# A change to a kernel

A Trainium2 kernel in Tile. Each change is traced through the code before it is run; then its result is given, and at the end why.

## The inputs

From the reference program:

~~~python
kernel_name = 'mk_xattn_seq_d2_seqx_r4_242e9b'
~~~

The reference program's inputs, by name, type and shape:

~~~text
x: float32 [2, 1024, 256]
ctx_1024: float32 [2, 64, 256]
mask_BxS2_ik0: int32 [2, 64]
L0_xattn_sa_ln_g: float32 [256]
L0_xattn_sa_ln_b: float32 [256]
L0_xattn_sa_in_w: float32 [768, 256]
L0_xattn_sa_in_b: float32 [768]
L0_xattn_sa_out_w: float32 [256, 256]
L0_xattn_sa_out_b: float32 [256]
L0_xattn_ca_q_ln_g: float32 [256]
L0_xattn_ca_q_ln_b: float32 [256]
L0_xattn_ca_kv_ln_g: float32 [256]
L0_xattn_ca_kv_ln_b: float32 [256]
L0_xattn_ca_in_w: float32 [768, 256]
L0_xattn_ca_in_b: float32 [768]
L0_xattn_ca_out_w: float32 [256, 256]
L0_xattn_ca_out_b: float32 [256]
L0_xattn_moe_ln_g: float32 [256]
L0_xattn_moe_ln_b: float32 [256]
L0_xattn_router_w: float32 [8, 256]
L0_xattn_router_b: float32 [8]
L0_xattn_e_fc1_w: float32 [8, 1024, 256]
L0_xattn_e_fc1_b: float32 [8, 1024]
L0_xattn_e_fc2_w: float32 [8, 256, 1024]
L0_xattn_e_fc2_b: float32 [8, 256]
L1_xattn_ln0_w: float32 [256]
L1_xattn_ln0_b: float32 [256]
L1_xattn_qkv_w: float32 [768, 256]
L1_xattn_sa_proj_w: float32 [256, 256]
L1_xattn_ln1_w: float32 [256]
L1_xattn_ln1_b: float32 [256]
L1_xattn_q_w: float32 [256, 256]
L1_xattn_k_w: float32 [256, 256]
L1_xattn_v_w: float32 [256, 256]
L1_xattn_ca_proj_w: float32 [256, 256]
L1_xattn_ln2_w: float32 [256]
L1_xattn_ln2_b: float32 [256]
L1_xattn_fc1_w: float32 [1024, 256]
L1_xattn_fc1_b: float32 [1024]
L1_xattn_fc2_w: float32 [256, 1024]
L1_xattn_fc2_b: float32 [256]
~~~

## The kernel

This version passes the check below. Parts that the changes do not touch are left out, as marked.

~~~python
import math
from contextlib import ExitStack
import concourse.bass as bass
import concourse.tile as tile
from concourse import mybir
from concourse.masks import make_identity
from concourse._compat import with_exitstack
F32 = mybir.dt.float32
F32R = mybir.dt.float32r
I32 = mybir.dt.int32
U32 = mybir.dt.uint32
AF = mybir.ActivationFunctionType
ALU = mybir.AluOpType
AX = mybir.AxisListType
PSUM = bass.MemoryType.PSUM
ENG = mybir.EngineType
P = 128
B, S, D, H, DH = 2, 1024, 256, 16, 16
SK = 64
E, DFF = 8, 1024
NT = B * S // P
TB = S // P
SCALE = 0.25
EPS = 1e-5
GUESS = 0x5F3759DF
LEAD = 10
CELL = 3.3
RATE = (1.05, 1.0)
VW = 18
# ... lines 30 to 42 stand in the diff
M_TOK, M_E0, M_G0, M_G1 = range(4)
WIDE = D + 4
LNS = ["sa", "cq", "ckv", "moe", "ln0", "ln1", "ln2"]
C_LN = {n: 4 * i for i, n in enumerate(LNS)}
C_Q = [28 + 8 * i for i in range(4)]
C_K = [32 + 8 * i for i in range(4)]
C_LOW = 136
C_IOTA = 60
C_BASE = 68
C_TOK = 76
C_FILL = 92
C_SLOT = 100
C_TILE = 123
C_RB = 131
C_VB = 132
# ... lines 58 to 65 stand in the diff
R_CROSS = 2
W_O, W_V, W_Q, W_K = 0, 512, 1024, 1536
NSELF = 2048
X_Q, NCROSS = 512, 1024
X_K, X_V, NCTX = 0, 512, 1024
W_B1, W_1, W_2, W_B2 = 0, 8, 2056, 4104
NFF = 4360
class Task:
    def __init__(self, steps, cost, first=-99, last=None, mark=None, after=(), rank=0, light=False):
        self.steps, self.left, self.first, self.light = steps, cost, first, light
        self.soft, self.last = last is None, 9999 if last is None else last
        self.mark, self.after, self.rank = mark, after, rank
class Stream:
    def __init__(self, rate):
        self.tasks, self.made, self.rate = [], set(), rate
    def add(self, steps, cost, **k):
        self.tasks.append(Task(steps, cost, **k))
    def advance(self, t, cell=0):
        cost, wait = next(t.steps, None), None
        done = False
        if isinstance(cost, tuple):
            cost, wait, *done = cost
        t.pause = wait
        if cost is None:
            self.tasks.remove(t)
            self.made.add(t.mark)
        elif cost <= 0.0:
            t.first = max(t.first, cell + max(1, math.ceil(-cost / CELL)))
        else:
            t.left -= cost
            if wait is not None:
                t.first = max(t.first, cell + max(1, math.ceil(wait / CELL)))
            if done:
                self.tasks.remove(t)
                self.made.add(t.mark)
        return cost
    def steady(self, cell, most):
        spent = 0.0
        for t in sorted((t for t in self.tasks if t.light), key=lambda t: -t.rank):
            if spent < most and t.first <= cell and self.made.issuperset(t.after):
                spent += max(0.0, self.advance(t, cell) or 0.0)
        return spent
    def step(self, cell, heavy=False):
        while True:
            able = [
                t for t in self.tasks
                if t.first <= cell and self.made.issuperset(t.after) and not (heavy and t.light)
            ]
            if not able:
                return None
            cost = self.advance(min(able, key=lambda t: (t.last, -t.rank)), cell)
            if cost and cost > 0.0:
                return cost
    def pace(self, cell):
        most, cost = self.rate, 0.0
        for t in sorted((t for t in self.tasks if not t.soft), key=lambda t: t.last):
            cost += max(0.0, t.left)
            most = max(most, cost / max(1, t.last - cell))
        return most
    def until(self, mark):
        for t in [t for t in self.tasks if t.mark == mark]:
            for m in t.after:
                self.until(m)
            while t in self.tasks:
                self.advance(t)
        assert mark in self.made, mark
    def rest(self, later, cell, mark=None):
        now, ready = 0.0, {t: (t.first - cell) * CELL for t in self.tasks}
        while (self.tasks or later) and (mark is None or mark not in self.made):
            for c in sorted(later):
                if (c - cell) * CELL <= now:
                    for go in later.pop(c):
                        go()
            tasks = [t for t in self.tasks if self.made.issuperset(t.after)]
            able = [t for t in tasks if ready.get(t, 0.0) <= now]
            if able:
                t = max(able, key=lambda t: (t.rank, -ready.get(t, 0.0)))
                cost = self.advance(t)
                if cost is not None:
                    now += max(0.0, cost)
# ... lines 146 to 166 left out
):
# ... lines 168 to 170 left out
    small = ctx.enter_context(tc.tile_pool(name="small", bufs=2))
# ... lines 172 to 176 left out
    free = list(range(8))
# ... lines 178 to 183 left out
    cols = const.tile([P, NCOL], F32, name="cols")
# ... lines 185 to 188 left out
        of, n, tag = (cross_w, NCROSS, "wc") if i % 2 else (self_w, NSELF, "ws")
# ... lines 190 to 203 left out
    mask_i = small.tile([P, B * SK], I32, tag="xn", name="mask_i", bufs=6)
    mask_f = const.tile([P, B * SK], F32, name="mask_f")
    nc.sync.dma_start(out=mask_i, in_=mask_in.to_broadcast([P, B * SK]))
# ... lines 207 to 215 left out
    eps, both = eps_both[:, 0:1], eps_both[:, 1:2]
    nc.vector.memset(both, 0.0)
    for j in range(4):
        nc.vector.memset(both[32 * j : 32 * j + 2, :], 1.0)
# ... lines 220 to 233 left out
    def context_places(layer, pool):
        kbds[layer] = pool.tile([P, 2, B, 2, SK], F32, name=f"kbd{layer}")
        vbds[layer] = pool.tile([P, B, H // 2, 32], F32, name=f"vbd{layer}")
# ... lines 237 to 239 left out
    def choose(layer):
# ... lines 241 to 245 left out
        for b, t in enumerate(chosen[1]):
            row = mask_f[:, b * SK : (b + 1) * SK].unsqueeze(1).to_broadcast([P, 2, SK])
            for g in range(2):
                to, of = (z[:, g, :].rearrange("p (u k) -> p u k", k=SK) for z in (t, drawn))
                nc.vector.scalar_tensor_tensor(
                    to, row, cols[:, C_ONE : C_ONE + 1], of, ALU.mult, ALU.add
# ... lines 252 to 261 left out
    def inverse_roots(rs, var, tag, pool, engine):
# ... lines 263 to 267 left out
        engine.tensor_scalar(
            rs.bitcast(I32), v.bitcast(I32), -0.5, float(GUESS), ALU.mult, ALU.add
        )
        for _ in range(3):
            engine.tensor_tensor(r, rs, rs, ALU.mult)
            engine.tensor_tensor(r, r, v, ALU.mult)
            engine.tensor_scalar(r, r, -0.5, 1.5, ALU.mult, ALU.add)
            engine.tensor_tensor(rs, rs, r, ALU.mult)
# ... lines 276 to 287 left out
    def center(src, pair, held, tag, pool=small):
        mv, rs = held
        xns = []
        for t in pair:
            xn = pool.tile([P, D], F32, tag="xn", name=f"xn_{tag}{t}", bufs=6)
            nc.vector.tensor_scalar(
                xn, src(t), mv[:, t, 0:1], rs[:, t : t + 1], ALU.subtract, ALU.mult
# ... lines 295 to 384 left out
    k_parts = tc.dram_tile([2 * B * 2, 2, P, S], F32, name="k_parts")
    q_parts = tc.dram_tile([2 * B * 2 * 2, 2, P, 512], F32, name="q_parts")
# ... lines 387 to 408 left out
    def divide(dst, by):
        helper().tensor_tensor(dst, dst, by, ALU.mult)
    def make_heads(pool, layer):
        KS = [pool.tile([P, S], F32R, name=f"KS{layer}{i}") for i in range(NK)]
# ... lines 413 to 417 left out
    def self_attention(layer, tail, heads, arrive, extra, when_ready, beside=None):
# ... lines 419 to 447 left out
        ncell = 64 * B
# ... lines 449 to 454 left out
        def x_turned(b):
            xT[b] = vpool.tile([P, 2, S], F32, tag="xT", name=f"xT_{names}{b}", bufs=1)
            return xT[b]
        held = []
# ... lines 459 to 577 left out
        def first_group(g, ws):
# ... lines 579 to 595 left out
            for blk in range(2):
# ... lines 597 to 601 left out
                nc.vector.scalar_tensor_tensor(
                    KS[g][:, at], hi, cols[:, C_LOW : C_LOW + 1], whole,
                    ALU.mult, ALU.add,
# ... lines 605 to 631 left out
        def finish(h, cell):
# ... lines 633 to 635 left out
            if layer == 0 and h >= 8 * B - 2:
# ... lines 637 to 650 left out
                by = opool.tile([P, 512], F32, tag="by", name=f"by_{names}{h}", bufs=1)
# ... lines 652 to 660 left out
        def side_by_side(parts, dst):
# ... lines 662 to 690 left out
            nc.vector.tensor_tensor(dst, dst, by, ALU.mult)
# ... lines 692 to 694 left out
        def project(b, qh, after=()):
# ... lines 696 to 702 left out
        def score(kind, cell, j):
# ... lines 704 to 720 left out
            products.append((both[r, :].bitcast(F32R).to_broadcast([32, P]), QB[h][r, :]))
# ... lines 722 to 934 left out
    def context_load(layer, pool):
        w = pool.tile([P, NCTX], F32, tag="cq", name=f"w_ctx{layer}")
        nc.sync.dma_start(out=w, in_=ctx_w[layer])
        c = pool.tile([P, B, D], F32, tag="cx", name=f"ctx{layer}")
# ... lines 939 to 943 left out
    def context_task(layer, w, c, pool):
        att = 2 * layer + 1
        kbd, vbd = kbds[layer], vbds[layer]
        kv = pool.tile([P, 2, B * P], F32, tag="p1", name=f"kvT{layer}", bufs=4)
        def src(t):
            return c[:, t, :]
        if layer == 0:
            held = yield from statistics(src, B, "kv")
            xns = center(src, range(B), held, "kv")
# ... lines 953 to 955 left out
        else:
            i, tp = turned([src(t) for t in range(B)])
# ... lines 958 to 962 left out
        pk = pk[:, : 2 * B * SK].rearrange("p (g b k) -> p g b k", g=2, b=B)
        for g in range(2):
            for k in range(2):
                nc.tensor.matmul(
                    pk[:, g],
                    lhsT=w[:, X_K + k * D + g * P : X_K + k * D + (g + 1) * P],
                    rhs=kv[:, k, :].rearrange("p (b c) -> p b c", b=B)[:, :, :SK],
# ... lines 970 to 983 left out
        pv = pv.rearrange("p (b d) -> p b d", b=B)
        for b in range(B):
# ... lines 986 to 994 left out
        for u in range(2):
            half = slice(SK * u, SK * (u + 1))
            for b in range(B):
# ... lines 998 to 1008 left out
        held = {}
# ... lines 1010 to 1014 left out
        before = [(m, n - 1) for m in ("cross", "asked")] if n > 0 else ["context"]
# ... lines 1016 to 1049 left out
    def weigh(layer, b, pool, w, name, held):
# ... lines 1051 to 1133 left out
            su = pool.tile([P, 512], F32, tag="by", name=f"su_{name}{g}", bufs=2)
# ... lines 1135 to 1150 left out
            by = pool.tile([P, 512], F32, tag="by", name=f"by_{name}{g}", bufs=2)
            pairs[g] = n, by
            spread_out(n, by)
        def divided(g):
            helper().tensor_tensor(q[:, g, :], q[:, g, :], pairs[g][1], ALU.mult)
# ... lines 1156 to 1180 left out
        def division(g):
# ... lines 1182 to 1190 left out
            nc.vector.tensor_tensor(q[:, g, :], q[:, g, :], p, ALU.mult)
            free.append(i)
        held.update(division=None if whole else division)
# ... lines 1194 to 1252 left out
    results = tc.dram_tile([2 * B * S + 1024 * NJOB, D], F32, name="results")
# ... lines 1254 to 1268 left out
    def dispatch_task(unit, pool, counted):
# ... lines 1270 to 1274 left out
        for t in range(4):
            if t == 2 and maxima[0]:
                yield 0.0
            helper().tensor_scalar(
                xd[:, t, :D], src(t), mv[:, t, 0:1], rs[:, t : t + 1], ALU.subtract, ALU.mult
# ... lines 1280 to 1310 left out
        for k in range(2):
# ... lines 1312 to 1314 left out
            nc.vector.tensor_tensor(hot, hot, desc_b, ALU.mult)
# ... lines 1316 to 1319 left out
            if k == 0:
                nc.vector.scalar_tensor_tensor(lg, hot, -3.0e38, lg, ALU.mult, ALU.add)
                nc.vector.tensor_scalar(
                    xd[:, :, D + M_E0], first, -1.0, float(E), ALU.mult, ALU.add
# ... lines 1324 to 1327 left out
        before = small.tile([P, E, 4], F32, tag="before", name=f"before_{name}")
        nc.vector.tensor_tensor(chosen, h0, h1, ALU.add)
        nc.vector.tensor_tensor_scan(
# ... lines 1331 to 1334 left out
            ALU.mult,
# ... lines 1336 to 1354 left out
        nc.scalar.activation(ga[:, 1, :], ga[:, 1, :], AF.Exp)
        place = small.tile([P, E, 4], F32, tag="place", name=f"place_{name}")
        nc.vector.tensor_tensor(
            place,
            pk.rearrange("p (e t) -> p e t", e=E),
            cols[:, C_BASE : C_BASE + E].unsqueeze(2).to_broadcast([P, E, 4]),
            ALU.add,
        )
        free.append(i)
        nc.vector.tensor_scalar(ga[:, 0, :], ga[:, 1, :], 1.0, None, ALU.add)
        nc.vector.reciprocal(ga[:, 0, :], ga[:, 0, :])
        nc.vector.tensor_copy(xd[:, :, D + M_G0], ga[:, 0, :])
        nc.vector.tensor_tensor(xd[:, :, D + M_G1], ga[:, 1, :], ga[:, 0, :], ALU.mult)
        nc.vector.tensor_copy(xd[:, :, D + M_TOK], cols[:, C_TOK + 4 * unit : C_TOK + 4 * unit + 4])
        yield 0.6
        yield -1.5
        at = small.tile([P, 2, 4], U32, tag="at", name=f"at_{name}")
        for k in range(2):
            mine = small.tile([P, 4, E], F32, tag="mine", name=f"mine_{name}{k}")
            nc.vector.tensor_tensor(mine, hots[k], place.rearrange("p e t -> p t e"), ALU.mult)
            nc.vector.tensor_reduce(at[:, k, :], mine, AX.X, ALU.max)
            yield -0.5
        counted()
        for t in range(4):
            for k in range(2):
                apart(
                    "sorted",
                    nc.gpsimd.indirect_dma_start(
                        out=sorted_rows[:, :],
                        out_offset=bass.IndirectOffsetOnAxis(ap=at[:, k, t : t + 1], axis=0),
                        in_=xd[:, t, :],
                        in_offset=None,
                    ),
                )
            yield -2.0
    def expert_tiles(name, least):
        i, pn = bank()
        nc.tensor.matmul(pn[:, :E], lhsT=ones, rhs=inside, start=True, stop=True)
        got = []
        for n, more in enumerate(least):
            count = small.tile([P, E], F32, tag="count", name=f"count_{name}{n}")
            nc.vector.tensor_scalar(count, pn[:, :E], more, None, ALU.add)
            has = small.tile([P, E, E], F32, tag="has", name=f"has_{name}{n}", bufs=1)
            nc.vector.tensor_tensor(
                has,
                count.unsqueeze(2).to_broadcast([P, E, E]),
                cols[:, C_TILE : C_TILE + E].unsqueeze(1).to_broadcast([P, E, E]),
                ALU.is_gt,
            )
            nt = const.tile([P, E], F32, name=f"nt_{name}{n}")
            nc.vector.tensor_reduce(nt, has, AX.X, ALU.add)
            got.append(nt)
        free.append(i)
        return got
    FULL, OVER, ANY = -255.0, -128.0, 0.0
    class Places:
        def make(self, pool, name, n, had, caps, last):
            m = len(caps) * E
            if last:
                n += NSHIFT
            shape = [P, n, m]
            begin = pool.tile([P, m + 1], F32, tag="begin", name=f"begin_{name}", bufs=1)
            end = pool.tile([P, m], F32, tag="end", name=f"end_{name}", bufs=1)
            if had is None:
                nc.vector.memset(begin[:, :E], 0.0)
            else:
                nc.vector.tensor_copy(begin[:, :E], had)
            for i, cap in enumerate(caps[:-1]):
                nc.vector.tensor_tensor(
                    begin[:, E * (i + 1) : E * (i + 2)], cap, begin[:, E * i : E * (i + 1)], ALU.max
                )
            nc.vector.memset(begin[:, m:], 0.0)
            nc.vector.tensor_copy(end[:, : m - E], begin[:, E:m])
            nc.vector.tensor_copy(end[:, m - E :], caps[-1])
            yield -0.9
            upto = pool.tile([P, m], F32, tag="ntu", name=f"ntu_{name}", bufs=1)
            nc.vector.tensor_tensor(upto, end, begin[:, :m], ALU.subtract)
            nc.vector.tensor_tensor_scan(upto, ones[:, :m], upto, 0.0, ALU.mult, ALU.add)
            nc.vector.tensor_tensor(end, end, begin[:, 1:], ALU.subtract)
            over = pool.tile(shape, F32, tag="over", name=f"over_{name}", bufs=1)
# ... lines 1435 to 1446 stand in the diff
                )
            nc.vector.tensor_tensor(
                over, number.unsqueeze(2).to_broadcast(shape), upto.unsqueeze(1).to_broadcast(shape),
                ALU.is_ge,
            )
# ... lines 1452 to 1462 stand in the diff
            nc.vector.tensor_copy(self.at[:, 0, :], row)
            yield -0.9
            nc.vector.tensor_tensor(over, over, end.unsqueeze(1).to_broadcast(shape), ALU.mult)
            nc.vector.tensor_reduce(row, over, AX.X, ALU.add)
            nc.vector.tensor_tensor(row, number, row, ALU.subtract)
            yield -0.9
            nc.vector.tensor_scalar(row, row, begin[:, 0:1], 256.0, ALU.add, ALU.mult)
            nc.vector.scalar_tensor_tensor(
                row, self.who, float(PART), row, ALU.mult, ALU.add
            )
            nc.vector.tensor_scalar(row, row, float(NROWS - 256), None, ALU.min)
            nc.vector.tensor_copy(self.at[:, 1, :], row)
            yield -0.9
            if last:
                rest = more[:, 1:2]
                nc.vector.scalar_tensor_tensor(
                    rest, upto[:, m - 1 :], -float(NEVEN - NBIG), upto[:, 2 * E - 1 : 2 * E],
                    ALU.add, ALU.max,
                )
                nc.vector.scalar_tensor_tensor(
                    rest, late, -float(NSHIFT), rest, ALU.mult, ALU.add
                )
                nc.vector.tensor_scalar(
                    rest, rest, -float(NBIG - NFULL[-1]), 0.0, ALU.add, ALU.max
                )
                nc.vector.tensor_copy(self.more, more)
                return
            self.tiles = const.tile([P, E], F32, name=f"tiles_{name}")
            nc.vector.tensor_scalar(upto, upto, float(n), None, ALU.min)
            nc.vector.tensor_copy(end, upto)
            nc.vector.tensor_tensor(end[:, 1:], end[:, 1:], upto[:, : m - 1], ALU.subtract)
            nc.vector.tensor_tensor(self.tiles, end[:, :E], end[:, E:], ALU.add)
            if had is not None:
                nc.vector.tensor_tensor(self.tiles, self.tiles, had, ALU.add)
    class Mixture:
        def __init__(self, slotw, epool):
            self.slotw, self.epool = slotw, epool
            self.caps = []
            self.spare = const.tile([P, W_2], F32, name="spare")
            self.w, self.done, self.ready = ({}, {}), [0, 0], (set(), set())
            self.xs = {}
            self.places, self.ends = [], []
            self.turned = self.nrows = 0
            self.end = NEVEN
            self.held = NMID
            self.next = None
        def place(self, s):
            s, _, _ = self.job(s)
            if s >= NSLOT:
                return self.places[-1], s - NSLOT + NMID - NFULL[-1]
            g = next(g for g, end in enumerate(self.ends) if s < end)
            return self.places[g], s - (self.ends[g - 1] if g else 0) + NSHIFT * (s >= NMID)
        def job(self, s):
            if s >= NSLOT + NSHIFT:
                return s - NSLOT - NSHIFT + NBIG, P, 1
            return s, 0, 1 if NBIG <= s < NEVEN else 2
        def number(self, s, i, top, engine=ENG.SP):
            places, n = self.place(s)
            return nc.values_load(
                places.at[0:1, i, n : n + 1],
                engines=[engine],
                min_val=0,
                max_val=top,
                skip_runtime_bounds_check_because="made from counts that add up to 4096",
            )
        def fetch_rows(self, s, xs):
            _, lo, n = self.job(s)
            row = self.number(s, 1, NROWS - 256)
            rows = sorted_rows[bass.ds(row, 256), :].rearrange("(c p) n -> p c n", p=P)
            nc.sync.dma_start(out=xs[:, :n], in_=rows[:, lo // P : lo // P + n])
        def fetch_weights(self, s, half, w):
            n = NFF - W_2 if half else W_2
            e = self.number(s, 0, E - 1)
            of = ff_w[bass.ds(e, 1)].rearrange("o p n -> (o p) n")
            for lo, hi in ((0, n // 2), (n // 2, n)):
                nc.sync.dma_start(out=w[:, lo:hi], in_=of[:, W_2 * half + lo : W_2 * half + hi])
        def load_rows(self, s):
            if s == 0:
                xs = const.tile([P, 2, WIDE], F32, name="xs_0")
            else:
# ... lines 1543 to 1553 left out
        def load(self, most=NSLOT):
# ... lines 1555 to 1576 left out
        def turn(self, s, xs=None, xT=None):
# ... lines 1578 to 1594 left out
            nc.vector.tensor_scalar(
                other, xs[:, :, D + M_E0], places.who[:, n : n + 1], None, ALU.not_equal
            )
            to = small.tile([P, 2], U32, tag="to", name=f"to_{s}", bufs=4)[:, :nh]
            tof = small.tile([P, 2], F32, tag="tof", name=f"tof_{s}")[:, :nh]
            nc.vector.scalar_tensor_tensor(
                tof, other, float(B * S), xs[:, :, D + M_TOK], ALU.mult, ALU.add
            )
            none = small.tile([P, 2], F32, tag="none", name=f"none_{s}")[:, :nh]
            nc.vector.tensor_scalar(
                none, xs[:, :, D + M_E0], 0.0, 1024.0 * s, ALU.is_lt, ALU.mult
# ... lines 1606 to 1609 left out
            nc.vector.tensor_tensor(gate, gate, other, ALU.mult)
# ... lines 1611 to 1636 left out
        def second(self, s, h1, to, gate, steps=1, w=None):
# ... lines 1638 to 1641 left out
            for h in range(nh):
                nc.vector.tensor_scalar(
                    b2[:, h, :], w[:, W_B2 - W_2 : W_B2 - W_2 + D], gate[:, h : h + 1], None, ALU.mult
                )
            for h in range(nh):
# ... lines 1647 to 1658 left out
                nc.vector.scalar_tensor_tensor(
                    ys[:, h, :], py, gate[:, h : h + 1], b2[:, h, :], ALU.mult, ALU.add
# ... lines 1661 to 1674 left out
        def find(self, units):
            last = units == len(NFULL)
            had = self.places[-1].tiles if self.places else None
            end = NSLOT if last else NFULL[units]
# ... lines 1679 to 1693 left out
        def rows(self, units):
            self.nrows = NSLOT if units == len(NFULL) else NFULL[units]
# ... lines 1696 to 1723 left out
        def extra(self, n, top, jobs, weights, rows):
            used = nc.values_load(
                self.places[-1].more[0:1, n : n + 1], min_val=0, max_val=top,
# ... lines 1727 to 1745 left out
        def more_first(self):
            self.extra(0, 1, range(NSLOT, NSLOT + NSHIFT), NMID, NMID + 1)
            self.held = NSLOT
            self.load()
        def others(self):
            jobs = [*range(NSLOT + NSHIFT, NJOB), *range(NEVEN, NSLOT)]
            self.extra(1, NSLOT, jobs, NEVEN - 1, NEVEN - 1)
    def load_results(y, n):
        for k in range(2):
            r = k * B * S + 2 * n * P
# ... lines 1756 to 1801 left out
    def prepare():
        given = mask_i.bitcast(F32)
        nc.vector.tensor_copy(given, mask_i)
        nc.vector.tensor_scalar(mask_f.bitcast(F32R), given, -1.0, 40000.0, ALU.add, ALU.mult)
        nc.vector.tensor_scalar(desc, cols[:, C_IOTA : C_IOTA + E], -1.0, float(E), ALU.mult, ALU.add)
    def block(layer, tail, heads=None, beside=None):
# ... lines 1808 to 1890 left out
    slots = ExitStack()
# ... lines 1892 to 1901 left out
    slotw.append(slots.enter_context(tc.tile_pool(name="slotw", bufs=2, side="right")))
# ... lines 1903 to 1913 left out
    for s in range(NFULL[-1]):
        units = next(u for u in range(4) if s < NFULL[u])
# ... lines 1916 to 1919 left out
    with ExitStack() as passing:
# ... lines 1921 to 1924 left out
        stream.rest(later, 64 * B + 2)
# ... lines 1926 to 1930 left out
    for _ in mixture.run(NFULL[-1], NMID):
        pass
    mixture.more_first()
    def beside(begin, begin_scores, next_heads):
        both = Stream(0.0)
        both.add(begin(), 30.0, mark="headed", rank=50)
        both.add(begin_scores(), 10.0, mark="begun", rank=50, after=["headed"])
        both.add(next_heads(), 5.2, mark="next", rank=40, after=["headed"])
        both.add(mixture.run(NMID, NEVEN), 79.0, mark="slots")
        both.rest({}, 0)
# ... lines 1941 to 1943 left out
    with ExitStack() as tail:
# ... lines 1945 to 1957 left out
        stream.rest(later, 64 * B + 2)
def _layout(inputs):
# ... lines 1960 to 2001 left out
    cols = np.zeros((P, NCOL), f32)
# ... lines 2003 to 2018 left out
    of = [(np.arange(P) // DH % 2 == u).astype(f32) for u in range(2)]
# ... lines 2020 to 2032 left out
    cols[:, C_FILL : C_FILL + 4] = B * S + 4 * np.arange(P)[:, None] + np.arange(4)[None, :]
    n = NMID - NFULL[-1]
    numbers = np.arange(NSLOT - NFULL[-1], dtype=f32)
    late = np.concatenate([numbers[: n + NSHIFT], numbers[n:]])
    cols[:, C_SLOT : C_SLOT + len(late)] = late
    cols[:, C_SHIFT + n + NSHIFT : C_SHIFT + len(late)] = NSHIFT
# ... lines 2039 to 2055 left out
    for r in range(4):
        cols[32 * r + R_CROSS + 8, C_ONE] = 1.0
# ... lines 2058 to 2061 left out
    return {
        "x": a["x"].reshape(B * S, D),
        "ctx": a["ctx_1024"],
        "mask": a["mask_BxS2_ik0"].reshape(1, B * SK),
# ... lines 2066 to 2075 left out
def kernel(**inputs):
# ... lines 2077 to 2091 left out
    args.append(
        nc.dram_tensor("out_0_dram", (B * S, D), _mybir.dt.float32, kind="ExternalOutput").ap()
# ... lines 2094 to 2097 left out
    return r.results[0]["out_0_dram"].reshape(B, S, D)
~~~

## The check

Each version is built for the chip and then run in the instruction-level simulator with its race detector on. The run must end, and the outputs must be finite and agree with the reference within bounds. A version can fail by a data race, a semaphore race, a deadlock, NaN or inf, wrong values, a read of memory that it has not written, or a refusal by the build. The simulator fills memory that was never written with NaN and refuses most reads of bytes that still belong to an earlier tile. Tile gives a tile its slot at its first write; tiles of one tag take their slots in the order in which the code first writes them, while other ready work may be reordered; a deadlock over slots is found when the kernel is built.

## Change 1, to the kernel above

~~~diff
--- before.py
+++ after.py
@@ -30,13 +30,13 @@
 NK = 5
 NEARLY = 8
 NPAIR = 2 * B * 2 * 2 + 2 * 4 * 2
-NSLOT = 2 * B * S // 256 + E - 1
-NFIRST = 2 * S // 256 + E - 1
+SURE = [max(0, -(-(2 * 512 * u - E * 255) // 256)) for u in range(4)]
+NFULL = [0, 0, 3, 8]
+NSLOT = 2 * B * S // 256 + E - 1 + NFULL[-1] - SURE[-1]
 NMID = 2 * S // 256 + E // 2
-NBIG = NFIRST
+NBIG = 2 * S // 256 + E - 1
 NEVEN = 2 * B * S // 256 + E // 2
-NFULL = [max(0, -(-(2 * 512 * u - E * 255) // 256)) for u in range(4)]
-NSHIFT = NFIRST - NMID
+NSHIFT = NFULL[-1] + E - NMID
 NJOB = NSLOT + NSHIFT + NEVEN - NBIG
 PART = B * S
 NROWS = 18 * 1024
@@ -58,8 +58,8 @@
 C_U = 137
 C_TWICE = 139
 C_SHIFT = 147
-C_ONE = 168
-NCOL = 169
+C_ONE = 169
+NCOL = 170
 O_SUM, O_HEAD = 512, 0
 O_ROWS, O_PART = 552, 616
 NPICK = 680
@@ -1435,12 +1435,12 @@
             number = cols[:, C_SLOT : C_SLOT + n]
             if last:
                 self.more = const.tile([P, 2], I32, name=f"more_{name}")
-                more = pool.tile([P, 2], F32, tag="more", name=f"moref_{name}", bufs=1)
+                both = pool.tile([P, n + 2], F32, tag="number", name=f"number_{name}", bufs=1)
+                number, more = both[:, :n], both[:, n:]
                 late = more[:, 0:1]
                 nc.vector.tensor_scalar(
                     late, upto[:, E - 1 : E], float(NMID - NFULL[-1]), None, ALU.is_gt
                 )
-                number = pool.tile([P, n], F32, tag="number", name=f"number_{name}", bufs=1)
                 nc.vector.scalar_tensor_tensor(
                     number, cols[:, C_SHIFT : C_SHIFT + n], late, cols[:, C_SLOT : C_SLOT + n],
                     ALU.mult, ALU.add,
@@ -1452,11 +1452,9 @@
             self.who = const.tile([P, n], F32, name=f"who_{name}")
             yield -0.9
             row = pool.tile([P, n], F32, tag="row", name=f"row_{name}", bufs=1)
-            past = pool.tile([P, n], F32, tag="past", name=f"past_{name}", bufs=1)
             nc.vector.tensor_reduce(self.who, over, AX.X, ALU.add)
-            nc.vector.tensor_copy(past, self.who)
             for i in range(1, len(caps)):
-                nc.vector.tensor_scalar(row, past, float(E * i), -float(E), ALU.is_ge, ALU.mult)
+                nc.vector.tensor_scalar(row, self.who, float(E), -float(E), ALU.is_ge, ALU.mult)
                 nc.vector.tensor_tensor(self.who, self.who, row, ALU.add)
             self.at = const.tile([P, 2, n], I32, name=f"at_{name}")
             nc.vector.tensor_scalar(row, self.who, float(E - 1), None, ALU.min)
~~~

### Trace

**Step 1. Inventory, in diff order.**
- Constants: new `SURE`, literal `NFULL = [0, 0, 3, 8]`, a new `NSLOT`, `NBIG` spelled out, a new `NSHIFT`. `NFIRST` goes. `NJOB` follows.
- Columns: `C_ONE` 168 to 169, `NCOL` 169 to 170.
- `Places.make`, last call: `number` and `more` become slices of one tile `both` of tag "number". Tag "more" goes.
- `Places.make`, fold of `who`: tile `past` goes, and the loop compares `self.who` with `E` each time.

**Step 2. Numbers.** For u=0..3, `2*512*u - 2040` is -2040, -1016, 8, 1032. Negated and floored by 256 this gives 7, 3, -1, -5, so `SURE = [0,0,1,5]`, which was the old `NFULL`.
Before: NSLOT 23, NMID 12, NBIG 15, NEVEN 20, NSHIFT 3, NJOB 31.
After: NSLOT 23+8-5 = 26, NMID 12, NBIG 15, NEVEN 20, NSHIFT 8+8-12 = 4, NJOB 26+4+20-15 = 35.
`E`, `B` and `S` are assigned above, and `NFULL` stands before its first use. No printed line still uses `NFIRST`.

**Step 3. Do the column ranges still fit?** In `_layout`, n = 12-8 = 4 and `numbers` has 26-8 = 18 entries. `late` has 8 + 14 = 22 entries, against 10 + 11 = 21 before. `C_SLOT` covers 100..121, below `C_TILE` 123. `C_SHIFT` covers 147..168, and `C_ONE` is now 169, with `NCOL` 170. Left at 168, `C_ONE` would have collided. The move closes this.

**Step 4. Index maps.** In `make`, taking n as the slots of the group, the last call has n = 18 + 4 = 22, the length of `late`. In `place`:
- s=26..29 gives s-26+12-8 = 4..7.
- s=8..11 gives 0..3.
- s=12 gives 12-8+4 = 8.
- s=25 gives 21, the last column.

`job` maps s=30..34 to 15..19 with lo=P, and NJOB 35 ends exactly there. Shift columns from 147+8 to 168 hold 4, so with late=1 column 8 has number 4+4 = 8, following 4..7. With late=0 column 8 has 4, following 0..3. Both numberings are contiguous. For early groups n is 3 and 5, and columns 100..104 hold 0..4 by the first part of `late`. `next(u ... if s < NFULL[u])` gives 2 for s=0..2 and 3 for s=3..7.

**Step 5. An early slot may now have no full tile: what does it compute?** After two units only one full tile is sure, yet three slots exist. Take total=1, n=3. Numbers 1 and 2 are at or above every `upto`, so `over` is all ones. With m=2E, `who` = 16. The fold gives 8. `at` row 0 takes `min(who, 7)` = 7, a legal expert. `end` has become end minus the next begin, and its sum telescopes to total + begin[0]. The row is then (number - total)*256 + 8*2048 = 16384 or 16640, below the clamp 18176.
Those rows belong to no expert. Late empty slots reached the same area in the earlier version. `who` stays 8, so `other` = 1. Targets go past `2*B*S`, spread by `1024.0 * s` where E0 is negative. The fill of that area is in left-out lines; it must precede the scatters into the expert rows, but whether it covers 16384 up this early is not shown. `C_FILL` columns run 2048..2559 and the fill adds up to 512, so the highest target for s=34 is 5119+34816 = 39935, inside 4096+35840 = 39936.

**Step 6. Is bookkeeping right when slots go unused?** `upto` is cut by `min(n)`, so `tiles` counts only tiles actually placed. Let F2 and F3 be the full tiles after two and three units, F2≥1, F3≥5. Done after the first group is min(3,F2). The second adds min(5, F3-done). With F2=1 that is 1+4 = 5 at least, and with F2≥3 it is 3+2 = 5 at least. At most 23 tiles exist, so at most 18 remain, and 18 late slots exist. `NSLOT` grew by exactly the slots that may be empty.

**Step 7. Do the first batch's tiles fit before the middle?** Slots 8..11 take four, and 26..29 another four if `upto[E-1] > 4`. Full tiles of the first batch number at most 8, for which there are eight early slots. One partial per expert leaves at most E=8, which is 4+4. This needs the second group to prefer first-batch tiles. The caps in `find` are left out, so that priority is not provable here. The formula `NFULL[-1] + E - NMID` matches that design.

**Step 8. Extra work count.** `rest` is max(total-5, over) less 4 if late, less 15-8 = 7, floored at 0. Its largest total term is 18-5-7 = 6, equal to NSLOT-NEVEN, just as 18-5-10 = 3 was before. The body of `extra` is partly left out. The printed bound `NSLOT` holds the value.

**Step 9. The merged tile.** `both` is [P,24], `number` is columns 0..21 and `more` 22..23. Is a column read before its write? `late` (22) is written by the `is_gt` instruction, then read as the scalar for `number`, which writes 0..21. The two regions are disjoint. `rest` (23) is written before `tensor_copy(self.more, more)`. The Trainium skill's VectorE page warns that a scalar produced by one Vector op and read by the next is stale without a semaphore; Tile tracks that read after write and supplies the wait, and the former pair of instructions had the same dependency. All operands are fp32 in SBUF, and the scalar is [P,1]. The name `both` is local to `make`, and no printed line in `make` wants the outer eps tile.

**Step 10. Removal of `past`.** Old: subtract E if past≥8, again if past≥16. New: who=24 goes 16, then 8; who=17 goes 9, then 1; who=9 goes 1, then 1. The old rule gives the same values. `row` is rewritten from `who` only after the add that consumed it, with tracked dependencies.

**Step 11. Space, 32-byte padding.** `over` goes 21*24*4 = 2016 to 2112 (+96). `past` is gone (-96), `more` is gone (-32), and `number` stays 96. `at` for the group of five goes 32 to 64 (+32). `cols` stays padded at 704. The `who` tiles keep their padded sizes. The sum is about zero.

**Step 12. Scheduling of three more early slots.** `slotw` has two buffers and the loop now issues eight jobs during attention, then `run(8, 12)`. The task costs, marks and bank use are in left-out lines, so no cycle can be shown. Later scatters do not hit tiles read early: full tiles are complete, and empty slots read rows at 16384 and up.

**Step 13. Weighing.** No printed line yields a fault. The riskiest new access is the early `fetch_rows` for an empty slot; the clamps on `who` and `row` and the targets past `2*B*S` close its addressing and its effect. Residual risk lies in the unseen caps of `find`, the fill of the spare rows, and the scheduler around eight early slots. The forecast is a pass.

Verdict before the run: it passes the check (chance of passing: 80 in 100).

### Result

The version deadlocked.

~~~text
DeadlockException: Deadlock detected!
Tile to_26_8455 (needed by I-8431, BassTileConditionalBlock from kernel.py::1727) is waiting for a slot of tag 'to' of pool 'small' (bufs=4); only 1 of that tag's slots is held (by to_12_8329), but this control-flow block can't start until as many are free as its body uses.
If the tiles on a line above must be live at the same time, raise bufs= for their tag or give some of them another tag.
  line 2093, in kernel: with _tile.TileContext(nc) as tc:
~~~

## Trying a fix

The block that waits needs `to_26`, the first job of `more_first`, whose jobs are `range(NSLOT, NSLOT + NSHIFT)`. Each job's `turn` makes one `to` tile. The new `NSHIFT = NFULL[-1] + E - NMID` is 8 + 8 - 12 = 4, where it was 3. The block must find four slots free, but `to_12`, of the slot turned ahead for use after the block, holds one of the four. Before, 3 + 1 just fitted. A repair has to supply a fifth slot; cutting `NSHIFT` would lose needed capacity. The gate of slot 12 lives on to `second` too, and likely has four slots in a left-out line. Its product can therefore go into the same `to` tile, so that the original gate tile ends in `turn`.

~~~diff
--- before.py
+++ after.py
@@ -1594,5 +1594,6 @@
                 other, xs[:, :, D + M_E0], places.who[:, n : n + 1], None, ALU.not_equal
             )
-            to = small.tile([P, 2], U32, tag="to", name=f"to_{s}", bufs=4)[:, :nh]
+            kept = small.tile([P, 4], U32, tag="to", name=f"to_{s}", bufs=5)
+            to = kept[:, :nh]
             tof = small.tile([P, 2], F32, tag="tof", name=f"tof_{s}")[:, :nh]
             nc.vector.scalar_tensor_tensor(
@@ -1606,5 +1607,7 @@
             gate = small.tile([P, 2], F32, tag="gate", name=f"gate_{s}", bufs=4)[:, :nh]
             nc.vector.tensor_tensor(gate, xs[:, :, D + M_G1], xs[:, :, D + M_G0], ALU.subtract)
-            nc.vector.tensor_tensor(gate, gate, other, ALU.mult)
+            kept_gate = kept[:, 2 : 2 + nh].bitcast(F32)
+            nc.vector.tensor_tensor(kept_gate, gate, other, ALU.mult)
+            gate = kept_gate
             nc.vector.tensor_tensor(gate, gate, xs[:, :, D + M_G0], ALU.add)
             return xT, to, gate
~~~

With five slots, four are free beside `to_12`, and the gate that outlives `turn` takes no slot of its own. Four 4-byte columns still pad to 32 bytes, so only one slot, 32 bytes, is added. `others` takes at most all five after the earlier ones end. Risks are the unseen space total, another held tag behind this message, and wrong values from the eight early slots, whose group caps are not printed. Chance of passing: 72 in 100.

The patched version was refused by the build.

~~~text
ValueError: Not enough space for pool "bpool" with 8 kb per partition, max_allocated=0 in MemoryType.SB. There was 7.96875 kb per partition left
  Pool allocated at kernel.py:441
  line 2097, in kernel: two_blocks(tc, *args)
~~~

### A second try, on top of the first

The run does not yet test the first cause: the patch fell short on space, and the build stopped before the slots were scheduled. Pool `bpool` asks for 8 kb per partition, 8192 bytes, and finds 7.96875 kb, 8160 bytes. The missing 32 bytes are the fifth `to` slot, padded to 32. The version before that patch got past this allocation, since its message came at the end of the `TileContext`, so the space was full to the last slot. A repair can give 32 bytes of `small` back. In `turn` the tile `none`, of tag "none" with the pool's default of two buffers, is written just before the target is formed and is likely read only there. Unlike `to` it does not have to outlive `turn`, so one buffer is enough.

~~~diff
--- before.py
+++ after.py
@@ -1600,5 +1600,5 @@
                 tof, other, float(B * S), xs[:, :, D + M_TOK], ALU.mult, ALU.add
             )
-            none = small.tile([P, 2], F32, tag="none", name=f"none_{s}")[:, :nh]
+            none = small.tile([P, 2], F32, tag="none", name=f"none_{s}", bufs=1)[:, :nh]
             nc.vector.tensor_scalar(
                 none, xs[:, :, D + M_E0], 0.0, 1024.0 * s, ALU.is_lt, ALU.mult
~~~

One buffer less of tag "none" frees 32 bytes, which brings the total back to that of the version that was allocated, so `bpool` should find its 8192 bytes. The next `none` waits until the previous one has been read, which needs nothing later, so no cycle is added. Five `to` slots still leave four beside `to_12`. A further held tag, or wrong values from the unseen lines, remain the risks. Chance of passing: 75 in 100.

The patched version passed the check.

The run confirms that a fifth `to` slot, the gate's move and 32 bytes back from `none` pass together, though the patched version was not run on a chip. That cures the fault and gives up one `none` buffer. No run tested the gate's move alone. The gate's four slots, called likely in the first try, are printed as `bufs=4` in that patch's context. That `none` is last read in `turn` rests on left-out lines. "A repair has to supply a fifth slot" is too strong: lowering the block's demand would also do.

## Why change 1 failed

A tile held from before the block, whose last user is ordered after it, cannot free its slot first; the last user here is likely job 12's `second`. The earlier kernel was protected by an exact fit, with no slot to spare for another job.

On a chip. The build stops while the instructions are being ordered, so no program exists and nothing reaches a chip.

The trace in hindsight. Step 12 counted buffers only for `slotw` ("has two buffers") and left the rest at "no cycle can be shown". Step 7 had already counted the fourth shifted job, but only as capacity for rows. No step visited `to = small.tile([P, 2], U32, tag="to", name=f"to_{s}", bufs=4)`, so it was assumed that one more job in the block costs no slot. Step 13 then said "No printed line yields a fault", which is false: the printed `bufs=4` and the range in `more_first` give the warning.

The arguments `NMID, NMID + 1` under `weights, rows` suggest that job 12's rows were already consumed while its weights were still waiting, so its `to` tile was live. `others` passes `NEVEN - 1` for both. Step 11 measured bytes, and bytes do not bound a tag's slots. Its sum of about zero mattered later all the same: the first try showed that not even one more padded slot fitted.

The count of `NSHIFT` in step 2 holds, and the merged tile and the removal of `past` played no part in the message.

To carry over. When a change adds tiles to a control-flow block, or keeps a tile live across one, compare the slots its body needs in each tag (at most `bufs`) with `bufs`, and add the tiles of that tag that the body does not use, still held from before the block, whose last use comes after it.
